# A change to a kernel

A Trainium2 kernel in raw Bass. Each change is traced through the code before it is run; then its result is given, and at the end why.

## The inputs

From the reference program:

~~~python
kernel_name = 'mk_gnn_resnorm_d1_gnn_r8_4a25e2'
_drawn_inputs = setup_inputs
def setup_inputs(seed: int=0):
    np.random.seed(seed)
    _w = jnp.asarray
    def _rec_inputs():
        import jax
        import jax.numpy as jnp
        _gk = jax.random.key(seed)
        x = -0.0005121 + 1.001 * jax.random.normal(jax.random.fold_in(_gk, 1), (12500, 64), jnp.float32)
        src = jax.random.randint(jax.random.fold_in(_gk, 2), (400000,), 0, 12500, jnp.int32)
        dst = jnp.minimum((12500 * jax.random.uniform(jax.random.fold_in(_gk, 3), (400000,)) ** 2.0).astype(jnp.int32), 99999)
        _o = jnp.argsort(dst, stable=True)
        src = src[_o]
        dst = dst[_o]
        edge_attr_64 = -8.16379e-05 + 0.999858 * jax.random.normal(jax.random.fold_in(_gk, 12), (400000, 64), jnp.float32)
        return (x, src, dst, edge_attr_64)
    x, src, dst, edge_attr_64 = _rec_inputs()
    def _L0_gnn_setup():
        import jax, jax.numpy as jnp
        import numpy as np
        N_NODES = 6250
        N_EDGES = 200000
        HID = 64
        key = jax.random.key(seed)
        ks = jax.random.split(key, 8)
        node_feat = jax.random.normal(ks[0], (N_NODES, HID), dtype=jnp.float32)
        edge_feat = jax.random.normal(ks[1], (N_EDGES, HID), dtype=jnp.float32)
        src = jax.random.randint(ks[2], (N_EDGES,), 0, N_NODES, dtype=jnp.int32)
        dst = jax.random.randint(ks[3], (N_EDGES,), 0, N_NODES, dtype=jnp.int32)
        s1 = 1.0 / np.sqrt(HID)
        s2 = 1.0 / np.sqrt(2 * HID)
        W1 = jax.random.uniform(ks[4], (HID, 2 * HID), jnp.float32, -s1, s1)
        b1 = jax.random.uniform(ks[5], (2 * HID,), jnp.float32, -s1, s1)
        W2 = jax.random.uniform(ks[6], (2 * HID, HID), jnp.float32, -s2, s2)
        b2 = jax.random.uniform(ks[7], (HID,), jnp.float32, -s2, s2)
        return {'node_feat': node_feat, 'edge_feat': edge_feat, 'src': src, 'dst': dst, 'W1': W1, 'b1': b1, 'W2': W2, 'b2': b2}
    _L0_gnn_all = _L0_gnn_setup()
    _L0_gnn_in = {k: v for k, v in _L0_gnn_all.items() if k in ('W1', 'b1', 'W2', 'b2')}
    del _L0_gnn_all
    return {'x': x, 'src': src, 'dst': dst, 'edge_attr_64': edge_attr_64, 'L0_gnn_W1': _L0_gnn_in['W1'], 'L0_gnn_b1': _L0_gnn_in['b1'], 'L0_gnn_W2': _L0_gnn_in['W2'], 'L0_gnn_b2': _L0_gnn_in['b2']}
def setup_inputs(seed=0):
    import zlib
    import numpy as np
    out = dict(_drawn_inputs(seed))
    spreads = {}
    factors = {'L0_gnn_b1': 3.143}
    for name, (base, spread) in spreads.items():
        noise = np.random.default_rng([zlib.crc32(name.encode()), seed]).standard_normal(out[name].shape)
        drawn = base * np.exp(spread * noise) if base else spread * noise
        out[name] = jnp.asarray(drawn.astype(out[name].dtype))
    for name, factor in factors.items():
        out[name] = (out[name] * factor).astype(out[name].dtype)
    return out
~~~

## The kernel

This version passes the check below. Parts that the changes do not touch are left out, as marked.

~~~python
import math
import numpy as np
from collections import namedtuple
from contextlib import ExitStack
import concourse.bass as bass
from concourse import mybir
P = 128
LN_EPS = 1e-5
PARTS = 3
TOP = 256
CROWS = 100
SLOT = 12
FINE = 16
RARE = 1e-7
Unit = namedtuple("Unit", "first width nodes block row passes")
Slot = namedtuple("Slot", "group col n width key_cols pieces")
Piece = namedtuple("Piece", "unit at cols opens closes")
def rare_above(mean, cap):
    if mean >= cap:
        return False
    term, total, k = math.exp(-mean + (cap + 1) * math.log(mean) - math.lgamma(cap + 2)), 0.0, cap + 1
    while term > 1e-30:
        total, k = total + term, k + 1
        term *= mean / k
    return total <= RARE
def plan(n_nodes, n_edges, counted, hi):
    before = lambda n: n_edges * math.sqrt(min(n, n_nodes) / n_nodes)
# ... lines 28 to 31 left out
    def runs(n, w):
        d, t = before(n + w) - before(n), 1
        while not rare_above(d, P * t - (FINE - 1)):
            t += 1
        return t
# ... lines 37 to 84 left out
def narrow_chunks(n_nodes, n_edges, chunk, wide, most):
    before = lambda n: n_edges * math.sqrt(min(n, n_nodes) / n_nodes)
    count = 0
    while count < most:
        at = chunk * (count + 1)
        node = math.ceil(n_nodes * ((at + 5.5 * math.sqrt(at * (1 - at / n_edges))) / n_edges) ** 2)
        mean = before(node + wide) - before(node + 1)
        tail = mean - chunk
        if tail <= 0 or math.exp(-tail * tail / (2 * mean)) > RARE:
            break
        count += 1
    return count
def in_sixteens(rows):
    return (0, rows // 16 * 16), (rows // 16 * 16, rows)
def within(value, top):
    return value if isinstance(value, int) else value.with_bounds(min_val=0, max_val=top)
def timeline(units, slots, groups, gathered, counted):
    cost = [x.n * (67 + 51 * x.width) + 290 for x in slots]
    S, total = len(slots), sum(cost)
    FIRST, LAST = 45.0, 20.0 + 9.4 * gathered + 1.4 * groups
# ... lines 105 to 128 left out
def build(nc, x, src, dst, edge_attr, w1, b1, w2, b2, out):
    f32, i32, i16, bf16 = mybir.dt.float32, mybir.dt.int32, mybir.dt.int16, mybir.dt.bfloat16
    f16 = mybir.dt.float16
    ALU, ACT, AX = mybir.AluOpType, mybir.ActivationFunctionType, mybir.AxisListType
    N, D = x.shape
    E = src.shape[0]
    HID = w1.shape[1]
    TILES = 5
    CHUNK = P * TILES
    NCH = E // CHUNK
    ROWS = NCH // TILES
    ROW = TILES * CHUNK
    RT = TILES * TILES
    CCH = CROWS * TILES
    GCH = NCH - CCH
    assert NCH % 2 == 1
    COUNTED = CCH * CHUNK
    assert NCH * CHUNK == E and ROWS * TILES == NCH and ROWS <= P
    SHIFT = 6
    WIN = 1 << SHIFT
    NWIN = -(-N // WIN)
    SLIM = WIN // 2
    NARROW_ROWS = narrow_chunks(N, E, CHUNK, SLIM, CCH) // TILES
    width_of = lambda kind, i: SLIM if kind == "count" and (i | 1) < NARROW_ROWS * TILES else WIN
    HI = -(-N // P)
    LOG_P = P.bit_length() - 1
    FH = 8
    FN = FH * P
    FB = N // FN
    FREST = HI - FB * FH
    LAST = N - (HI - 1) * P
    AGG = max(HI * P, N + WIN)
    assert FB % 2 == 0 and FREST == 2 and FREST * P <= 512
    FINES = ROW // FINE
    CFINE = CROWS * FINES
    UNITS, SLOTS, WINDOWS, RANGES = plan(N, E, COUNTED, HI)
    NU, NS, GROUPS = len(UNITS), len(SLOTS), len(RANGES)
    BLOCKS = UNITS[-1].block + 1
    assert UNITS[-1].first + UNITS[-1].nodes <= N and BLOCKS >= 4 and GROUPS <= P
    SPAN = max(b - a for a, b in RANGES)
    REC = 3 * FINE
    RUN = P // FINE
    PAD = max(0, max(RANGES[r // P][1] + RUN * j + RUN for r, (_, _, j) in enumerate(WINDOWS)) - CFINE)
    assert PAD <= 5 * P
    DENSE = [u for u, x in enumerate(UNITS) if max(x.passes) * P > TOP]
    single = lambda g: len({(w, j) for _, w, j in WINDOWS[g * P:g * P + P]}) == 1 and all(
        n - m == w for (m, w, _), (n, _, _) in zip(WINDOWS[g * P:g * P + P], WINDOWS[g * P + 1:g * P + P]))
    LISTED = next(g for g in range(GROUPS) if all(single(k) for k in range(g, GROUPS)))
    LIST = LISTED * P
    EVEN = [(a, b) for a in range(LISTED, GROUPS) for b in range(a + 1, GROUPS + 1)
# ... lines 179 to 181 left out
    BLOCK_UNITS = [[u for u, x in enumerate(UNITS) if x.block == b] for b in range(BLOCKS)]
    BLOCK_ROWS = [sum(UNITS[u].nodes for u in us) for us in BLOCK_UNITS]
    BLOCK_NODE = [UNITS[us[0]].first for us in BLOCK_UNITS]
    UNIT_END = {p.unit: s for s, x in enumerate(SLOTS) for p in x.pieces if p.closes}
    BLOCK_END = [UNIT_END[us[-1]] for us in BLOCK_UNITS]
    PIECES = [(s, k) for s, x in enumerate(SLOTS) for k in range(len(x.pieces))]
    SLOT_PIECES = [sum(len(x.pieces) for x in SLOTS[:s + 1]) for s in range(NS)]
    UNIT_PIECES = {SLOTS[s].pieces[k].unit: n + 1 for n, (s, k) in enumerate(PIECES)}
    BANKS = 3
    GROUP_FIRST = [next(s for s, x in enumerate(SLOTS) if x.group == g) for g in range(GROUPS)]
    GROUP_LAST = [max(s for s, x in enumerate(SLOTS) if x.group == g) for g in range(GROUPS)]
    GATHERS_AT, JOBS_AT = timeline(UNITS, SLOTS, GROUPS, GCH, CCH)
    PLACE = {(kind, i): place for jobs in JOBS_AT for place, kind, i in jobs}
    at_slots = lambda pairs: {s: [g for t, g in pairs if t == s] for s in {t for t, _ in pairs}}
    EARLY_GROUPS = 2
    later = range(EARLY_GROUPS, GROUPS)
    VISITS = [s for s in range(NS) if JOBS_AT[s]]
    TABLE_AT = {g: max([s for s in VISITS if GROUP_FIRST[g] - 11 < s < GROUP_FIRST[g] - 4] + [max(0, GROUP_FIRST[g] - 11)])
                for g in later}
    SEARCH_LOAD = at_slots([(max(0, TABLE_AT[g] - 13), g) for g in later])
    SEARCH = at_slots([(max(0, TABLE_AT[g] - 6), g) for g in later])
    SUBTRACT = at_slots([(max(0, TABLE_AT[g] - 1), g) for g in later])
    TURN_TABLE = at_slots([(TABLE_AT[g], g) for g in later])
    MULTIPLY, TURN_SUMS, ADD_SUMS = {}, {}, {}
    for b in range(BLOCKS):
        s0, s1 = BLOCK_END[b] + 2, (BLOCK_END[b + 1] - 1 if b + 1 < BLOCKS else NS)
        s0, n = min(s0, NS), max(1, s1 - s0)
        for k in range(n):
            MULTIPLY.setdefault(min(s0 + k, NS), []).append((b, HI * k // n, HI * (k + 1) // n))
        to = min(s0 + n + 2, NS)
        calm = [t for t in range(to, NS) if not any(k in TURN_TABLE for k in range(t, t + 4))]
        to = ([t for t in calm if t in VISITS and t < to + 6] + calm[:1] + [NS])[0]
        TURN_SUMS.setdefault(to, []).append(b)
        ADD_SUMS.setdefault(min(to + 3, NS), []).append(b)
    XC = PARTS * D + 1
    LAG = 4
    assert all(JOBS_AT[s][0][0] % LAG == 0 for s in VISITS)
    OSLOTS = 4
    RING = 3
    TABLES = 3
    GSLOTS, CSLOTS = 10, 6
    edge_v = edge_attr.rearrange("(c p j) f -> c p (j f)", p=P, j=TILES)
# ... lines 224 to 228 left out
    record_dram = nc.dram_tensor("edge_records", (CFINE + PAD, REC), i16, kind="Internal").ap()
    most_dram = nc.dram_tensor("fine_most", (CFINE,), i16, kind="Internal").ap()
    chunk_dram = nc.dram_tensor("chunk_rows", (2, NCH), i32, kind="Internal").ap()
    with ExitStack() as ctx:
        def sb(name, shape, dt=f32):
            return ctx.enter_context(nc.sbuf_tensor(name, shape, dt))
        def sem(name):
            return ctx.enter_context(nc.semaphore(name))
        ident = sb("ident", [P, P])
# ... lines 238 to 247 left out
        degrees = sb("degrees", [P, BLOCKS])
# ... lines 249 to 256 left out
        oh_key = [sb(f"oh_key{k}", [P, SLOT * HI], bf16) for k in range(RING)]
        tables = [sb(f"tables{k}", [P, 2 * P, 2], f16) for k in range(TABLES)]
        records = [sb(f"records{k}", [P, RUN * REC], i16) for k in range(2)]
        keys = [sb(f"keys{k}", [P, P]) for k in range(2)]
        lows = [sb(f"lows{k}", [P, P], f16) for k in range(2)]
        most_b = [sb(f"most_b{k}", [P, SPAN], i16) for k in range(2)]
        less_b = sb("less_b", [P, SPAN], bf16)
        found = [sb(f"found{k}", [P, 1]) for k in range(2)]
        run_at = [sb(f"run_at{k}", [P, 1], i32) for k in range(2)]
        node_t = sb("node_t", [P, GROUPS])
        node_key = sb("node_key", [P, GROUPS])
        run_t = sb("run_t", [P, GROUPS])
        sums = sb("sums", [P, XC])
        most = x_parts[0:ROWS, 4 * ROW:4 * ROW + FINES].bitcast(i16)
        least = sb("least", [ROWS, TILES])
        chunk_most = sb("chunk_most", [ROWS, TILES])
        span_i = sb("span_i", [ROWS, TILES], i32)
        chunk_out = sb("chunk_out", [ROWS, 2, TILES], i32)
        w1_sb = sb("w1_sb", [P, HID])
        w2_sb = sb("w2_sb", [HID, D])
        b1_sb = sb("b1_sb", [HID, 1])
        b2_all = sb("b2_all", [P, D])
        eps = sb("eps", [P, 1])
        less_top = sb("less_top", [P, 1])
        zero = sb("zero", [P, 1])
# ... lines 282 to 297 left out
        XH = HI // 2
# ... lines 299 to 310 left out
        counted_ps = ctx.enter_context(nc.psum_tensor("counted_ps", [P, 2048], f32))
# ... lines 312 to 316 left out
        chunk_ps = [ctx.enter_context(nc.psum_tensor(f"chunk_ps{k}", [P, 512], f32)) for k in range(2)]
        sums_ps = ctx.enter_context(nc.psum_tensor("sums_ps", [P, 512], f32))
        turn_ps = ctx.enter_context(nc.psum_tensor("turn_ps", [P, 512], f32))
# ... lines 320 to 331 left out
        x_pad, x_ones = sem("x_pad"), sem("x_ones")
        parted = [[sem(f"parted{h}_{k}") for k in range(PARTS)] for h in range(2)]
        rest = [sem("rest0"), sem("rest1")]
        biased = sem("biased")
        agg_zeroed, degrees_zeroed, over_zeroed = sem("agg_zeroed"), sem("degrees_zeroed"), sem("over_zeroed")
        most_in = [sem("most_in0"), sem("most_in1")]
        searched, run_ready = sem("searched"), sem("run_ready")
        records_in = [sem("records_in0"), sem("records_in1")]
        keys_ready, tables_turned, tables_copied = sem("keys_ready"), sem("tables_turned"), sem("tables_copied")
        slot_made, piece_used, iotas_set = sem("slot_made"), sem("piece_used"), sem("iotas_set")
        unit_kept, unit_checked = sem("unit_kept"), sem("unit_checked")
        block_summed, sums_copied, sums_turned = sem("block_summed"), sem("sums_copied"), sem("sums_turned")
        cin = [sem(f"cin{s}") for s in range(CSLOTS)]
        gin = [sem(f"gin{s}") for s in range(GSLOTS)]
        gathered = [sem(f"gathered{s}") for s in range(GSLOTS)]
        marked, summed, added = sem("marked"), sem("summed"), sem("added")
        signs_made, signs_summed, redo_step, redo_known = (sem("signs_made"), sem("signs_summed"), sem("redo_step"),
                                                           sem("redo_known"))
        redo_in, redo_gathered, redo_marked = sem("redo_in"), sem("redo_gathered"), sem("redo_marked")
        redo_summed, redo_added = sem("redo_summed"), sem("redo_added")
        redo_done, redo_iota = sem("redo_done"), sem("redo_iota")
        x_res_in = [sem("x_res_in0"), sem("x_res_in1")]
        (hid_summed, hid_ready, y_summed, res_ready, tot_ready, cen_ready, sq_ready, var_ready, std_ready, rstd_ready,
         out_ready) = (sem(n) for n in ("hid_summed", "hid_ready", "y_summed", "res_ready", "tot_ready", "cen_ready",
                                        "sq_ready", "var_ready", "std_ready", "rstd_ready", "out_ready"))
# ... lines 357 to 359 left out
        TURNED = {"idx": (in_chunk(src_f), [count_ps[0][:, 0:512], count_ps[0][:, 512:1024]], 4),
                  "rel": (in_chunk(rel), chunk_ps, 4)}
        def turns(name):
            _, banks, per = TURNED[name]
            for g, k in enumerate(range(0, RT, per)):
                n = min(per, RT - k)
                yield k, n, banks[g % 2][:, 0:n * ROWS].rearrange("p (k t) -> p k t", k=n)
        NTURNS = {name: len(list(turns(name))) for name in TURNED}
        ADDED = {}
# ... lines 369 to 378 left out
        ALL_ADDED = len(ADDED)
# ... lines 380 to 383 left out
        LISTS = 0
# ... lines 385 to 396 left out
        NLISTS, EVENS = 2 * len(runs_of), len(EVEN) + 1
        CONSTS = 10
        assert sum(n * t for _, n, _, t in runs_of) == LIST
        @block.sync
        def _(sp):
            for to, of, done in ((src_i, src_v, src_in), (dst_i, dst_v, dst_in)):
                for a, b in in_sixteens(ROWS):
                    sp.dma_start(to[a:b, :], of[a:b, :]).then_inc(done, 16)
            def load_gathered(k):
                s = k % GSLOTS
                sp.dma_start(gmsg[:, s * TILES * D:(s + 1) * TILES * D], edge_v[CCH + k]).then_inc(gin[s], 16)
            def load_counted(i):
                s = i % CSLOTS
                sp.dma_start(cmsg[:, s * TILES * D:(s + 1) * TILES * D], edge_v[i]).then_inc(cin[s], 16)
            def load_most(g):
                a, b = RANGES[g]
                if g >= 2:
                    sp.wait_ge(searched, g - 1)
                sp.dma_start(most_b[g % 2][:, 0:b - a],
                             most_dram[a:b].rearrange("(o n) -> o n", o=1).broadcast_to([P, b - a])).then_inc(most_in[g % 2], 16)
# ... lines 417 to 461 left out
            def load_x(b, k):
                sp.dma_start(x_res[k], x_v[:, bass.ds(within(b * FH, (FB - 1) * FH), FH), :]).then_inc(x_res_in[k], 16)
            sp.wait_ge(block_summed, BLOCKS)
            load_x(0, 0)
            load_x(1, 1)
# ... lines 467 to 477 left out
            def store(b, k):
                sp.wait_ge(out_ready, b + 1)
                sp.dma_start(out_v[:, bass.ds(within(b * FH, (FB - 1) * FH), FH), :], outb[k]).then_inc(stored[k], 16)
# ... lines 481 to 496 left out
        def _(pool):
# ... lines 498 to 500 left out
            nc.gpsimd.affine_select(out=ident[:, :], in_=ident[:, :], compare_op=ALU.not_equal, fill=1.0, base=0,
                                    pattern=[[-1, P]], channel_multiplier=1).then_inc(idents_made, 1)
            def iota(to, pattern, base, done, by_row=0):
                nc.gpsimd.iota(to, pattern=pattern, base=base, channel_multiplier=by_row,
                               allow_small_or_imprecise_dtypes=True).then_inc(done, 1)
            nc.gpsimd.memset(zeros_b[:, :], 0.0).then_inc(consts_made, 1)
            nc.gpsimd.memset(below_half[:, :], -(P - 1) / (2.0 * P)).then_inc(consts_made, 1)
# ... lines 508 to 521 left out
            nc.gpsimd.memset(signs[:, :], 0.0).then_inc(signs_made, 1)
            nc.gpsimd.memset(degrees[:, :], 0.0).then_inc(degrees_zeroed, 1)
            nc.gpsimd.memset(over[:, len(DENSE):], 0.0).then_inc(over_zeroed, 1)
            nc.gpsimd.memset(x_all[:, (HI - 1) * D:], 0.0).then_inc(x_pad, 1)
            def gather(k, j):
                t = k % GSLOTS
                if j == 0:
                    pool.wait_ge(gin[t], 16 * (k // GSLOTS + 1))
                at, of = t * TILES + j, k * TILES + j
                pool.indirect_dma_start(gmsg[:, at * D:(at + 1) * D], None, x,
                                        bass.IndirectOffsetOnAxis(ap=idx_t[:, of:of + 1], axis=0),
                                        compute_op=ALU.add).then_inc(gathered[t], 16)
            def load_records(g):
                pool.wait_ge(run_ready, g + 1)
                pool.wait_ge(records_out, 48)
                if g >= 2:
                    pool.wait_ge(tables_turned, g - 1)
                pool.indirect_dma_start(records[g % 2][:, :], None, record_dram,
                                        bass.IndirectOffsetOnAxis(ap=run_at[g % 2][:, 0:1], axis=0)
                                        ).then_inc(records_in[g % 2], 16)
# ... lines 542 to 552 left out
            with pool.If(0 < redo):
                nc.gpsimd.iota(win_start, pattern=[[WIN, NWIN]], base=0, channel_multiplier=0,
                               allow_small_or_imprecise_dtypes=True).then_inc(redo_iota, 1)
                with pool.Fori(32, 32 * NCH + 1, 32) as due:
                    pool.wait_ge(consts_made, CONSTS)
                    pool.wait_ge(redo_in, due)
                    for j in range(TILES):
                        pool.indirect_dma_start(gmsg[:, j * D:(j + 1) * D], None, x,
                                                bass.IndirectOffsetOnAxis(ap=idx_redo[:, j:j + 1], axis=0),
                                                compute_op=ALU.add).then_inc(redo_gathered, 16)
            def normalize(b, k, n=FH, first=False):
                pool.wait_ge(rstd_ready, b + 1)
                if not first:
                    pool.wait_ge(stored[k], b * 8 - 8 * k)
                nc.gpsimd.tensor_tensor(outb[k][:, 0:n, :], cen[k][:, 0:n, :],
                                        rstd[k][:, 0:n].unsqueeze(2).broadcast_to([P, n, D]),
                                        ALU.mult).then_inc(out_ready, 1)
            def bias(b, k, n=FH):
                pool.wait_ge(x_res_in[k], b * 8 + (16 - 8 * k) if n == FH else b * 8 + 32)
                nc.gpsimd.tensor_tensor(x_res[k][:, 0:n, :], x_res[k][:, 0:n, :],
                                        b2_all[:, :].unsqueeze(1).broadcast_to([P, n, D]), ALU.add).then_inc(biased, 1)
            pool.wait_ge(weights_in, 80)
            bias(0, 0)
# ... lines 576 to 589 left out
        def _(act):
            act.wait_ge(consts_made, CONSTS)
            nc.scalar.copy(lists[:, 3 * ROW:], zeros_b[:, 0:1].broadcast_to([P, AGG - 3 * ROW])).then_inc(agg_zeroed, 1)
            act.wait_ge(src_in, 32)
            nc.scalar.activation(hi, src_i[0:CROWS, :], ACT.Identity, bias=below_half[0:CROWS, 0:1],
                                 scale=1.0 / P).then_inc(src_scaled, 1)
            nc.scalar.copy(src_f, src_i).then_inc(src_copied, 1)
            def part(h, k):
                if k == 0:
                    act.wait_ge(x_in, 32)
                else:
                    act.wait_ge(rest[h], k)
                nc.scalar.copy(x_part(h, k),
                               x_half[h].rearrange("p (h f) -> p h f", h=XH)).then_inc(parted[h][k], 1)
            for g, (k, n, ps) in enumerate(turns("idx")):
                act.wait_ge(turned["idx"], g + 1)
                nc.scalar.copy(idx_t[:, :].rearrange("p (t k) -> p k t", k=RT)[:, k:k + n, :],
                               ps[:, :, CROWS:ROWS]).then_inc(taken["idx"], 1)
            for g, (k, n, ps) in enumerate(turns("rel")):
                act.wait_ge(turned["rel"], g + 1)
                nc.scalar.copy(rel_t[:, :].rearrange("p (t k) -> p k t", k=RT)[:, k:k + n, :], ps).then_inc(taken["rel"], 1)
            act.wait_ge(records_made, 2)
            act.wait_ge(rel_made, 1)
            act.wait_ge(src_copied, 1)
            nc.scalar.copy(lists[:, 0:2 * ROW], zeros_b[:, 0:1].broadcast_to([P, 2 * ROW])).then_inc(agg_zeroed, 1)
            def copy_tables(g):
                act.wait_ge(tables_turned, g + 1)
                if g >= TABLES:
                    act.wait_ge(slot_made, GROUP_LAST[g - TABLES] + 1)
                nc.scalar.activation(tables[g % TABLES][:, :, :], turn_ps[:, 0:2 * P].unsqueeze(2).broadcast_to([P, 2 * P, 2]),
                                     ACT.Relu, bias=zero[:, 0:1]).then_inc(tables_copied, 1)
            for g in range(EARLY_GROUPS):
                copy_tables(g)
            act.wait_ge(most_out, 32)
            act.wait_ge(chunk_made, 2)
            for h in range(2):
                part(h, 0)
            nc.scalar.copy(x_cols[:, :, PARTS * D], ones_b[:, 0:HI]).then_inc(x_ones, 1)
            def keep_unit(u):
                unit = UNITS[u]
                act.wait_ge(piece_used, UNIT_PIECES[u])
                if u == BLOCK_UNITS[unit.block][0]:
                    if unit.block == 0:
                        act.wait_ge(records_out, 48)
                    elif unit.block == 1:
                        for h in range(2):
                            act.wait_ge(parted[h][PARTS - 1], 1)
                    else:
                        act.wait_ge(block_summed, unit.block - 1)
                ps = unit_ps[u % BANKS][:, 0:unit.nodes * HI]
                to = counts[unit.block % 2][:, :].rearrange("p (h r) -> p h r", r=P)[:, :, unit.row:unit.row + unit.nodes]
                nc.scalar.copy(to, ps.rearrange("p (n h) -> p h n", h=HI)).then_inc(unit_kept, 1)
                if u in DENSE:
                    act.wait_ge(unit_kept, u + 1)
                    k = DENSE.index(u)
                    nc.scalar.activation(ps, ps, ACT.Relu, bias=less_top[:, 0:1],
                                         accum_out=over[:, k:k + 1]).then_inc(unit_checked, 1)
            def copy_sums(b):
                n = BLOCK_ROWS[b]
                act.wait_ge(block_summed, b + 1)
                if b >= 1:
                    act.wait_ge(sums_turned, b)
                else:
                    act.wait_ge(degrees_zeroed, 1)
                nc.scalar.copy(degrees[0:n, b:b + 1], sums_ps[0:n, XC - 1:XC])
                nc.scalar.copy(sums[0:n, 0:XC - 1], sums_ps[0:n, 0:XC - 1]).then_inc(sums_copied, 1)
            for s in range(NS + 1):
                for g in TURN_TABLE.get(s, []):
                    copy_tables(g)
                for piece in SLOTS[s].pieces if s < NS else ():
                    if piece.closes:
                        keep_unit(piece.unit)
                if s in (4, 8):
                    k = s // 4
                    for h in range(2):
                        part(h, k)
                for b, _, upto in MULTIPLY.get(s, []):
                    if upto == HI:
                        copy_sums(b)
            act.wait_ge(weights_in, 80)
            def relu(b, k, n=FH, first=False):
                act.wait_ge(hid_summed, b + 1)
                if not first:
                    act.wait_ge(y_summed, b - 1)
                nc.scalar.activation(hid[k][:, 0:n * P], count_ps[k][:, 0:n * P], ACT.Relu,
                                     bias=b1_sb[:, 0:1]).then_inc(hid_ready, 1)
            def square(b, k, n=FH):
                act.wait_ge(cen_ready, b + 1)
                nc.scalar.activation(sq[k][:, 0:n, :], cen[k][:, 0:n, :], ACT.Square).then_inc(sq_ready, 1)
            def root(b, k, n=FH):
                act.wait_ge(var_ready, b + 1)
                nc.scalar.activation(std[k][:, 0:n], var[k][:, 0:n], ACT.Sqrt, bias=eps[:, 0:1],
                                     scale=1.0 / D).then_inc(std_ready, 1)
# ... lines 683 to 697 left out
        def _(dve):
            chain = [0]
            def link(ins):
                chain[0] += 1
                ins.then_inc(step, 1)
                dve.wait_ge(step, chain[0])
            fine = lambda a: a.rearrange("t (b e) -> t b e", e=FINE)
            dve.wait_ge(idents_made, 2)
            nc.vector.tensor_copy(ident_h[:, :], ident[:, :]).then_inc(idents_made, 1)
            dve.wait_ge(consts_made, CONSTS)
            nc.vector.tensor_copy(key_pairs, iota_key[:, :].bitcast(f32)).then_inc(iotas_set, 1)
# ... lines 709 to 714 left out
            nc.vector.scalar_tensor_tensor(out=record_out[:, :, FINE:FINE + FINE // 2].bitcast(f16), in0=fine(hi), scalar=-float(P),
                                           in1=fine(src_i[0:CROWS, :]), op0=ALU.mult, op1=ALU.add).then_inc(records_made, 1)
            dve.wait_ge(lists_moved, 32)
            for k in range(2):
                nc.vector.tensor_copy(list_f[k], list_i[k]).then_inc(list_read, 1)
            nc.vector.scalar_tensor_tensor(out=record_out[:, :, 0:FINE], in0=fine(dst_i[0:CROWS, :]), scalar=float(HI),
                                           in1=fine(hi), op0=ALU.mult, op1=ALU.add).then_inc(records_made, 1)
            dve.wait_ge(list_turned, 1)
            dve.wait_ge(evens_made, EVENS)
            nc.vector.tensor_copy(node_t[:, 0:LISTED], turn_ps[:, 0:LISTED]).then_inc(list_kept, 1)
            nc.vector.tensor_copy(run_t[:, 0:LISTED], turn_ps[:, P:P + LISTED]).then_inc(list_kept, 1)
            dve.wait_ge(list_kept, 2)
            nc.vector.tensor_scalar(node_key[:, :], node_t[:, :], float(HI), -1.0, ALU.mult, ALU.add).then_inc(list_kept, 1)
            dve.wait_ge(list_kept, 3)
            def search(g):
                a, b = RANGES[g]
                dve.wait_ge(most_in[g % 2], 16 * (g // 2 + 1))
                nc.vector.tensor_scalar(less_b[:, 0:b - a], most_b[g % 2][:, 0:b - a], node_t[:, g:g + 1], 0.0, ALU.is_lt,
                                        ALU.add, accum_out=found[g % 2][:, 0:1]).then_inc(searched, 1)
                dve.wait_ge(searched, g + 1)
                if g >= 2:
                    dve.wait_ge(records_in[g % 2], 16 * (g // 2))
                nc.vector.scalar_tensor_tensor(out=run_at[g % 2][:, :], in0=found[g % 2][:, :], scalar=float(a),
                                               in1=run_t[:, g:g + 1], op0=ALU.add, op1=ALU.add).then_inc(run_ready, 1)
            def subtract(g):
                dve.wait_ge(records_in[g % 2], 16 * (g // 2 + 1))
                if g >= 2:
                    dve.wait_ge(tables_turned, g - 1)
                low = records[g % 2][:, :].bitcast(f16).rearrange("p (b k) -> p b k", k=REC)[:, :, 2 * FINE:REC]
                nc.vector.tensor_copy(lows[g % 2][:, :].rearrange("p (b e) -> p b e", e=FINE), low).then_inc(keys_ready, 1)
                of = records[g % 2][:, :].bitcast(f32).rearrange("p (b k) -> p b k", k=REC // 2)[:, :, 0:FINE]
                nc.vector.tensor_scalar(keys[g % 2][:, :].rearrange("p (b e) -> p b e", e=FINE), of, node_key[:, g:g + 1],
                                        float(8 * HI), ALU.subtract, ALU.min).then_inc(keys_ready, 1)
            for g in range(EARLY_GROUPS):
                search(g)
# ... lines 750 to 771 left out
            def mark(pair):
                (place, kind, i), n = pair[0], len(pair) * TILES
                c, w = i if kind == "count" else CCH + i, width_of(kind, i)
                if place >= 2 * OSLOTS:
                    dve.wait_ge(summed, place - 2 * OSLOTS + 2)
                nc.vector.tensor_tensor(
                    onehot[place // 2 % OSLOTS][:, 0:n * w].rearrange("p (j n) -> p j n", j=n),
                    node_ps[:, 0:w].unsqueeze(1).broadcast_to([P, n, w]),
                    rel_t[:, c * TILES:c * TILES + n].unsqueeze(2).broadcast_to([P, n, w]),
                    ALU.is_equal).then_inc(marked, 1)
            JOB = {place: (kind, i) for jobs in JOBS_AT for place, kind, i in jobs}
            at_regs = {kind: [dve.alloc_register(f"at_{kind}{k}") for k in range(TILES)] for kind in ("gather", "count")}
            def add(place):
                kind, i = JOB[place]
                if i % TILES == 0:
                    row = (i if kind == "count" else CCH + i) // TILES
                    dve.load(at_regs[kind], chunk_out[row:row + 1, 1, :])
                at = dve.snap(at_regs[kind][i % TILES], min_val=0, max_val=N - 1)
                before = ADDED_BEFORE["chunk", place]
                dve.wait_ge(summed, min(place | 1, NCH - 1) + 1)
                if before:
                    dve.wait_ge(added, before)
                w = width_of(kind, i)
                to = halves[place % 2][:, bass.ds(at, w)]
                nc.vector.tensor_tensor(to, to, chunk_ps[place // 2 % 2][place % 2 * D:(place % 2 + 1) * D, 0:w],
                                        ALU.add).then_inc(added, 1)
            def add_sums(b):
                n, first = BLOCK_ROWS[b], BLOCK_NODE[b]
                dve.wait_ge(sums_turned, b + 1)
                if ADDED_BEFORE["block", b]:
                    dve.wait_ge(added, ADDED_BEFORE["block", b])
                to = halves[0][:, first:first + n]
                nc.vector.tensor_tensor(to, to, turn_ps[0:D, 256:256 + n], ALU.add).then_inc(added, 1)
            def make_slot(s):
                slot = SLOTS[s]
                n, w = slot.n, slot.key_cols
                dve.wait_ge(tables_copied, slot.group + 1)
                if s >= RING:
                    dve.wait_ge(piece_used, SLOT_PIECES[s - RING])
# ... lines 811 to 820 left out
            def take_part(h, k):
                dve.wait_ge(parted[h][k], 1)
                left = x_half[h].rearrange("p (h f) -> p h f", h=XH)
                nc.vector.tensor_tensor(left, left, x_part(h, k), ALU.subtract).then_inc(rest[h], 1)
            for s in range(NS + 1):
                for q in range(0, len(JOBS_AT[s]), 4):
                    quad = JOBS_AT[s][q:q + 4]
                    for place, _, _ in quad:
                        if place >= LAG:
                            add(place - LAG)
                    for k in range(0, len(quad), 2):
                        mark(quad[k:k + 2])
                if s == NS:
                    for place in range(NCH - LAG, NCH):
                        add(place)
                for g in SEARCH.get(s, []):
                    search(g)
                for g in SUBTRACT.get(s, []):
                    subtract(g)
                for b in ADD_SUMS.get(s, []):
                    add_sums(b)
                if s in (3, 7):
                    k = s // 4
                    for h in range(2):
                        take_part(h, k)
                if s < NS:
                    make_slot(s)
            dve.wait_ge(unit_kept, NU)
            dve.wait_ge(unit_checked, len(DENSE))
            dve.wait_ge(wide_seen, 1)
            dve.wait_ge(sums_copied, BLOCKS)
            dve.wait_ge(signs_made, 2)
            nc.vector.tensor_reduce(signs[:, 0:1], degrees[:, :], axis=AX.X, op=ALU.add).then_inc(signs_made, 1)
            nc.vector.tensor_reduce(signs[:, 1:2], over[:, :], axis=AX.X, op=ALU.max).then_inc(signs_made, 1)
            nc.vector.tensor_reduce(signs[0:ROWS, 2:3], chunk_out[:, 0, :], axis=AX.X, op=ALU.max).then_inc(signs_made, 1)
            dve.wait_ge(signs_summed, 1)
            nc.vector.tensor_scalar(signs_row[:, 0:1], sums_ps[0:1, 256:257], float(COUNTED), None,
                                    ALU.not_equal).then_inc(redo_step, 1)
            nc.vector.tensor_reduce(signs_row[:, 1:2], sums_ps[0:1, 257:259], axis=AX.X, op=ALU.add).then_inc(redo_step, 1)
            dve.wait_ge(redo_step, 2)
            nc.vector.tensor_tensor(signs_row[:, 2:3], signs_row[:, 0:1], signs_row[:, 1:2], ALU.add).then_inc(redo_step, 1)
            dve.wait_ge(redo_step, 3)
            nc.vector.tensor_scalar(redo_i[:, :], signs_row[:, 2:3], 1.0, None, ALU.min).then_inc(redo_known, 1)
            dve.wait_ge(redo_known, 1)
            redo = dve.value_load(redo_i[0:1, 0:1], min_val=0, max_val=1)
            more = dve.alloc_register("extra_windows")
            extra_regs, least_regs = [dve.alloc_register("extra")], [dve.alloc_register("least")]
            with dve.If(0 < redo):
# ... lines 869 to 874 left out
                with dve.Fori(0, NCH) as c:
# ... lines 876 to 879 left out
                    with dve.Fori(0, extra + 1) as w:
                        due = dve.snap(more, min_val=1, max_val=NCH * NWIN)
                        nc.vector.scalar_tensor_tensor(
# ... lines 883 to 885 left out
                            in1=rel_t[:, bass.ds(c * TILES, TILES)].unsqueeze(2).broadcast_to([P, TILES, WIN]),
                            op0=ALU.add, op1=ALU.is_equal).then_inc(redo_marked, 1)
                        dve.wait_ge(redo_summed, due)
                        to = halves[0][:, bass.ds((first_at + w * WIN).with_bounds(min_val=0, max_val=N - 1), WIN)]
                        nc.vector.tensor_tensor(to, to, chunk_ps[0][0:D, 0:WIN], ALU.add).then_inc(redo_added, 1)
                        dve.wait_ge(redo_added, due)
                        dve.reg_add(more, more, 1)
                    nc.vector.memset(signs_row[:, 3:4], 0.0).then_inc(redo_done, 1)
            def center(b, k, n=FH):
                dve.wait_ge(y_summed, b + 1)
                dve.wait_ge(biased, b + 1)
                y = chunk_ps[k][:, 0:n * D].rearrange("p (h f) -> p h f", h=n)
                nc.vector.tensor_tensor(res[k][:, 0:n, :], y, x_res[k][:, 0:n, :], ALU.add).then_inc(res_ready, 1)
                dve.wait_ge(res_ready, b + 1)
                nc.vector.tensor_reduce(tot[k][:, 0:n], res[k][:, 0:n, :], axis=AX.X, op=ALU.add).then_inc(tot_ready, 1)
                dve.wait_ge(tot_ready, b + 1)
                nc.vector.scalar_tensor_tensor(
                    out=cen[k][:, 0:n, :], in0=tot[k][:, 0:n].unsqueeze(2).broadcast_to([P, n, D]),
                    scalar=-1.0 / D, in1=res[k][:, 0:n, :], op0=ALU.mult, op1=ALU.add).then_inc(cen_ready, 1)
            def variance(b, k, n=FH):
                dve.wait_ge(sq_ready, b + 1)
                nc.vector.tensor_reduce(var[k][:, 0:n], sq[k][:, 0:n, :], axis=AX.X, op=ALU.add).then_inc(var_ready, 1)
            def invert(b, k, n=FH):
                dve.wait_ge(std_ready, b + 1)
                nc.vector.reciprocal(rstd[k][:, 0:n], std[k][:, 0:n]).then_inc(rstd_ready, 1)
            def recenter(b, k, n=FH):
                dve.wait_ge(out_ready, b - 1)
                center(b, k, n)
# ... lines 914 to 928 left out
        def _(pe):
            pe.wait_ge(idents_made, 2)
            def turn(name):
                flat, _, _ = TURNED[name]
                for g, (k, n, ps) in enumerate(turns(name)):
                    if g >= 2:
                        pe.wait_ge(taken[name], g - 1)
                    for i in range(n):
                        s, j = divmod(k + i, TILES)
                        tr = nc.tensor.transpose(ps[:, i, :], flat[0:ROWS, s, j, :], ident[0:ROWS, 0:ROWS])
                    tr.then_inc(turned[name], 1)
# ... lines 940 to 948 left out
            def turn_table(g, added_sums=0):
                pe.wait_ge(keys_ready, 2 * g + 2)
                pe.wait_ge(idents_made, 3)
                if g:
                    pe.wait_ge(tables_copied, g)
                if added_sums:
                    pe.wait_ge(added, added_sums)
                nc.tensor.transpose(turn_ps[:, 0:P], keys[g % 2][:, :], ident[:, :])
                nc.tensor.matmul(turn_ps[:, P:2 * P], lows[g % 2][:, :], ident_h[:, :], start=True, stop=True).then_inc(tables_turned, 1)
            for g in range(EARLY_GROUPS):
                turn_table(g)
            pe.wait_ge(taken["rel"], NTURNS["rel"])
            pe.wait_ge(taken["idx"], NTURNS["idx"])
            def rows_of(place, kind, i):
                if kind == "count":
                    s = i % CSLOTS
                    pe.wait_ge(cin[s], 16 * (i // CSLOTS + 1))
                    return [cmsg[:, s * TILES * D:(s + 1) * TILES * D]]
                s = i % GSLOTS
                pe.wait_ge(gathered[s], 16 * TILES * (i // GSLOTS + 1))
                return [gmsg[:, s * TILES * D:(s + 1) * TILES * D]]
            def products(pair):
# ... lines 971 to 976 left out
                for n in range(max(len(x) for x in steps)):
                    for half, (place, kind, i) in enumerate(pair):
                        if n < len(steps[half]):
                            (of, j), w = steps[half][n], width_of(kind, i)
                            mm = nc.tensor.matmul(chunk_ps[place // 2 % 2][half * D:(half + 1) * D, 0:w], of[:, j * D:(j + 1) * D],
                                                  onehot[place // 2 % OSLOTS][:, (half * TILES + j) * w:(half * TILES + j + 1) * w], start=(n == 0),
                                                  stop=(n + 1 == len(steps[half])))
                mm.then_inc(summed, len(pair))
            def count_piece(s, k):
                slot, piece = SLOTS[s], SLOTS[s].pieces[k]
# ... lines 987 to 993 left out
                for i, col in enumerate(piece.cols):
                    n = piece.at + i
                    mm = nc.tensor.matmul(unit_ps[u % BANKS][:, col:col + slot.key_cols],
                                          oh_lo[s % RING][:, n * P:(n + 1) * P],
                                          oh_key[s % RING][:, n * slot.key_cols:(n + 1) * slot.key_cols],
                                          start=(piece.opens and i == 0), stop=False, skip_group_check=True)
                mm.then_inc(piece_used, 1)
            def multiply(b, h0, h1):
                n = BLOCK_ROWS[b]
                if h0 == 0:
                    for h in range(2):
                        pe.wait_ge(parted[h][PARTS - 1], 1)
                    pe.wait_ge(x_ones, 1)
                    pe.wait_ge(unit_kept, BLOCK_UNITS[b][-1] + 1)
                    if b:
                        pe.wait_ge(sums_copied, b)
                for h in range(h0, h1):
                    mm = nc.tensor.matmul(sums_ps[0:n, 0:XC], counts[b % 2][:, h * P:h * P + n],
                                          x_parts[:, h * XC:(h + 1) * XC], start=(h == 0), stop=(h == HI - 1))
                if h1 == HI:
                    mm.then_inc(block_summed, 1)
            def turn_sums(b, tables_due):
                n = BLOCK_ROWS[b]
                pe.wait_ge(sums_copied, b + 1)
                pe.wait_ge(tables_copied, tables_due)
                if b:
                    pe.wait_ge(added, ADDED["block", b - 1])
                for k in range(PARTS):
                    mm = nc.tensor.matmul(turn_ps[0:D, 256:256 + n], sums[0:n, k * D:(k + 1) * D], ident[0:n, 0:n],
                                          start=(k == 0), stop=(k == PARTS - 1))
                mm.then_inc(sums_turned, 1)
            tables_due, last_turned = EARLY_GROUPS, None
            for s in range(NS + 1):
                for k in range(0, len(JOBS_AT[s]), 2):
                    products(JOBS_AT[s][k:k + 2])
                late = {b for b, _, _ in MULTIPLY.get(s, [])}
                for b in TURN_SUMS.get(s, []):
                    if b not in late:
                        turn_sums(b, tables_due)
                        last_turned = b
                for g in TURN_TABLE.get(s, []):
                    turn_table(g, 0 if last_turned is None else ADDED["block", last_turned])
                    tables_due = g + 1
# ... lines 1037 to 1049 left out
            pe.wait_ge(signs_made, 5)
            nc.tensor.matmul(sums_ps[0:1, 256:259], ones_f[:, :], signs[:, :], start=True, stop=True).then_inc(signs_summed, 1)
            pe.wait_ge(redo_known, 1)
            redo = pe.value_load(redo_i[0:1, 0:1], min_val=0, max_val=1)
            more = pe.alloc_register("extra_windows_pe")
            extra_reg = [pe.alloc_register("extra_pe")]
            with pe.If(0 < redo):
                pe.reg_mov(more, 1)
                pe.wait_ge(chunk_rows_in, 32)
                with pe.Fori(0, NCH) as c:
# ... lines 1060 to 1062 left out
                    with pe.Fori(0, extra + 1) as w:
                        pe.wait_ge(redo_marked, pe.snap(more, min_val=1, max_val=NCH * NWIN))
                        for j in range(TILES):
                            mm = nc.tensor.matmul(chunk_ps[0][0:D, 0:WIN], gmsg[:, j * D:(j + 1) * D],
                                                  onehot[0][:, j * WIN:(j + 1) * WIN], start=(j == 0), stop=(j == TILES - 1))
                        mm.then_inc(redo_summed, 1)
                        pe.reg_add(more, more, 1)
                pe.wait_ge(redo_done, NCH + 1)
                nc.tensor.matmul(sums_ps[:, 0:1], ones_b[:, :], ones_b[:, 0:1], start=True, stop=True)
            def hidden(b, k, n=FH, first=False):
                if not first:
                    pe.wait_ge(hid_ready, b - 1)
                for o in range(0, n * P, 512):
                    m = min(512, n * P - o)
                    mm = nc.tensor.matmul(count_ps[k][:, o:o + m], w1_sb[:, :], lists[:, bass.ds(within(b * FN + o, AGG - m), m)],
                                          start=True, stop=True)
                mm.then_inc(hid_summed, 1)
            def project(b, k, n=FH, first=False):
                pe.wait_ge(hid_ready, b + 1)
                if not first:
                    pe.wait_ge(res_ready, b - 1)
                for i in range(n):
                    mm = nc.tensor.matmul(chunk_ps[k][:, i * D:(i + 1) * D], hid[k][:, i * P:(i + 1) * P], w2_sb[:, :],
                                          start=(i == 0), stop=(i == n - 1), skip_group_check=True)
                mm.then_inc(y_summed, 1)
            hidden(0, 0, first=True)
            hidden(1, 1, first=True)
# ... lines 1090 to 1101 left out
INPUTS = ["x", "src", "dst", "edge_attr_64", "L0_gnn_W1", "L0_gnn_b1", "L0_gnn_W2", "L0_gnn_b2"]
def kernel(**inputs):
# ... lines 1104 to 1107 left out
    for name in INPUTS:
        a = np.ascontiguousarray(inputs[name])
        arrays[f"in_{name}"] = a
        args.append(nc.dram_tensor(f"in_{name}", a.shape, mybir.dt.from_np(a.dtype), kind="ExternalInput").ap())
    shape = inputs["x"].shape
    args.append(nc.dram_tensor("out_nodes", shape, mybir.dt.float32, kind="ExternalOutput").ap())
# ... lines 1114 to 1117 left out
~~~

## The check

Each version is built for the chip and then run in the instruction-level simulator with its race detector on. The run must end, and the outputs must be finite and agree with the reference within bounds. A version can fail by a data race, a semaphore race, a deadlock, NaN or inf, wrong values, a read of memory that it has not written, or a refusal by the build. The simulator fills memory that was never written with NaN and refuses most reads of bytes that still belong to an earlier tile.

## Change 1, to the kernel above

~~~diff
--- before.py
+++ after.py
@@ -8,7 +8,7 @@
 LN_EPS = 1e-5
 PARTS = 3
 TOP = 256
-CROWS = 100
+CROWS = 97
 SLOT = 12
 FINE = 16
 RARE = 1e-7
@@ -202,13 +202,14 @@
     SEARCH = at_slots([(max(0, TABLE_AT[g] - 6), g) for g in later])
     SUBTRACT = at_slots([(max(0, TABLE_AT[g] - 1), g) for g in later])
     TURN_TABLE = at_slots([(TABLE_AT[g], g) for g in later])
-    MULTIPLY, TURN_SUMS, ADD_SUMS = {}, {}, {}
+    MULTIPLY, ADD_PARTS, TURN_SUMS, ADD_SUMS = {}, {}, {}, {}
     for b in range(BLOCKS):
         s0, s1 = BLOCK_END[b] + 2, (BLOCK_END[b + 1] - 1 if b + 1 < BLOCKS else NS)
         s0, n = min(s0, NS), max(1, s1 - s0)
         for k in range(n):
             MULTIPLY.setdefault(min(s0 + k, NS), []).append((b, HI * k // n, HI * (k + 1) // n))
-        to = min(s0 + n + 2, NS)
+        ADD_PARTS.setdefault(min(s0 + n + 2, NS), []).append(b)
+        to = min(s0 + n + 3, NS)
         calm = [t for t in range(to, NS) if not any(k in TURN_TABLE for k in range(t, t + 4))]
         to = ([t for t in calm if t in VISITS and t < to + 6] + calm[:1] + [NS])[0]
         TURN_SUMS.setdefault(to, []).append(b)
@@ -266,7 +267,7 @@
         node_t = sb("node_t", [P, GROUPS])
         node_key = sb("node_key", [P, GROUPS])
         run_t = sb("run_t", [P, GROUPS])
-        sums = sb("sums", [P, XC])
+        sums = sb("sums", [P, D])
         most = x_parts[0:ROWS, 4 * ROW:4 * ROW + FINES].bitcast(i16)
         least = sb("least", [ROWS, TILES])
         chunk_most = sb("chunk_most", [ROWS, TILES])
@@ -341,6 +342,7 @@
         slot_made, piece_used, iotas_set = sem("slot_made"), sem("piece_used"), sem("iotas_set")
         unit_kept, unit_checked = sem("unit_kept"), sem("unit_checked")
         block_summed, sums_copied, sums_turned = sem("block_summed"), sem("sums_copied"), sem("sums_turned")
+        degrees_kept, parts_added = sem("degrees_kept"), sem("parts_added")
         cin = [sem(f"cin{s}") for s in range(CSLOTS)]
         gin = [sem(f"gin{s}") for s in range(GSLOTS)]
         gathered = [sem(f"gathered{s}") for s in range(GSLOTS)]
@@ -644,15 +646,12 @@
                     k = DENSE.index(u)
                     nc.scalar.activation(ps, ps, ACT.Relu, bias=less_top[:, 0:1],
                                          accum_out=over[:, k:k + 1]).then_inc(unit_checked, 1)
-            def copy_sums(b):
+            def keep_degrees(b):
                 n = BLOCK_ROWS[b]
                 act.wait_ge(block_summed, b + 1)
-                if b >= 1:
-                    act.wait_ge(sums_turned, b)
-                else:
+                if b == 0:
                     act.wait_ge(degrees_zeroed, 1)
-                nc.scalar.copy(degrees[0:n, b:b + 1], sums_ps[0:n, XC - 1:XC])
-                nc.scalar.copy(sums[0:n, 0:XC - 1], sums_ps[0:n, 0:XC - 1]).then_inc(sums_copied, 1)
+                nc.scalar.copy(degrees[0:n, b:b + 1], sums_ps[0:n, XC - 1:XC]).then_inc(degrees_kept, 1)
             for s in range(NS + 1):
                 for g in TURN_TABLE.get(s, []):
                     copy_tables(g)
@@ -665,7 +664,7 @@
                         part(h, k)
                 for b, _, upto in MULTIPLY.get(s, []):
                     if upto == HI:
-                        copy_sums(b)
+                        keep_degrees(b)
             act.wait_ge(weights_in, 80)
             def relu(b, k, n=FH, first=False):
                 act.wait_ge(hid_summed, b + 1)
@@ -795,6 +794,17 @@
                 to = halves[place % 2][:, bass.ds(at, w)]
                 nc.vector.tensor_tensor(to, to, chunk_ps[place // 2 % 2][place % 2 * D:(place % 2 + 1) * D, 0:w],
                                         ALU.add).then_inc(added, 1)
+            def add_parts(b):
+                n = BLOCK_ROWS[b]
+                part = lambda k: sums_ps[0:n, k * D:(k + 1) * D]
+                dve.wait_ge(block_summed, b + 1)
+                if b:
+                    dve.wait_ge(sums_turned, b)
+                nc.vector.tensor_copy(sums[0:n, :], part(0)).then_inc(parts_added, 1)
+                dve.wait_ge(parts_added, 2 * b + 1)
+                nc.vector.tensor_tensor(sums[0:n, :], sums[0:n, :], part(1), ALU.add).then_inc(parts_added, 1)
+                dve.wait_ge(parts_added, 2 * b + 2)
+                nc.vector.tensor_tensor(sums[0:n, :], sums[0:n, :], part(2), ALU.add).then_inc(sums_copied, 1)
             def add_sums(b):
                 n, first = BLOCK_ROWS[b], BLOCK_NODE[b]
                 dve.wait_ge(sums_turned, b + 1)
@@ -837,8 +847,11 @@
                     search(g)
                 for g in SUBTRACT.get(s, []):
                     subtract(g)
-                for b in ADD_SUMS.get(s, []):
-                    add_sums(b)
+                for b in sorted({*ADD_PARTS.get(s, []), *ADD_SUMS.get(s, [])}):
+                    if b in ADD_PARTS.get(s, []):
+                        add_parts(b)
+                    if b in ADD_SUMS.get(s, []):
+                        add_sums(b)
                 if s in (3, 7):
                     k = s // 4
                     for h in range(2):
@@ -848,7 +861,7 @@
             dve.wait_ge(unit_kept, NU)
             dve.wait_ge(unit_checked, len(DENSE))
             dve.wait_ge(wide_seen, 1)
-            dve.wait_ge(sums_copied, BLOCKS)
+            dve.wait_ge(degrees_kept, BLOCKS)
             dve.wait_ge(signs_made, 2)
             nc.vector.tensor_reduce(signs[:, 0:1], degrees[:, :], axis=AX.X, op=ALU.add).then_inc(signs_made, 1)
             nc.vector.tensor_reduce(signs[:, 1:2], over[:, :], axis=AX.X, op=ALU.max).then_inc(signs_made, 1)
@@ -1007,6 +1020,7 @@
                     pe.wait_ge(unit_kept, BLOCK_UNITS[b][-1] + 1)
                     if b:
                         pe.wait_ge(sums_copied, b)
+                        pe.wait_ge(degrees_kept, b)
                 for h in range(h0, h1):
                     mm = nc.tensor.matmul(sums_ps[0:n, 0:XC], counts[b % 2][:, h * P:h * P + n],
                                           x_parts[:, h * XC:(h + 1) * XC], start=(h == 0), stop=(h == HI - 1))
@@ -1018,10 +1032,7 @@
                 pe.wait_ge(tables_copied, tables_due)
                 if b:
                     pe.wait_ge(added, ADDED["block", b - 1])
-                for k in range(PARTS):
-                    mm = nc.tensor.matmul(turn_ps[0:D, 256:256 + n], sums[0:n, k * D:(k + 1) * D], ident[0:n, 0:n],
-                                          start=(k == 0), stop=(k == PARTS - 1))
-                mm.then_inc(sums_turned, 1)
+                nc.tensor.matmul(turn_ps[0:D, 256:256 + n], sums[0:n, :], ident[0:n, 0:n], start=True, stop=True).then_inc(sums_turned, 1)
             tables_due, last_turned = EARLY_GROUPS, None
             for s in range(NS + 1):
                 for k in range(0, len(JOBS_AT[s]), 2):
~~~

### Trace

1. The hunks in order.
 - `CROWS = 100` becomes 97. This moves CCH, GCH, COUNTED, CFINE, record sizes, the plan and the timeline.
 - `ADD_PARTS` is added at `min(s0 + n + 2, NS)`, and the turn search starts one slot later, at `s0 + n + 3`.
 - `sums` shrinks from [P, 193] to [P, 64].
 - Semaphores `degrees_kept` and `parts_added` are new.
 - ScalarE's `copy_sums` becomes `keep_degrees`, which reads sums_ps column 192.
 - VectorE gains `add_parts`, which reads sums_ps columns 0:192 and writes `sums`.
 - The VectorE slot loop merges ADD_PARTS and ADD_SUMS.
 - The sign section waits on `degrees_kept` instead of `sums_copied`.
 - `multiply` also waits on `degrees_kept`.
 - `turn_sums` becomes a single matmul.

2. CROWS. E = 400000 and CHUNK = 640, so NCH = 625, ROWS = 125, ROW = 3200. CCH goes from 500 to 485 and GCH from 125 to 140. COUNTED = 485*640 = 310400. Does CROWS = 97 break a partition rule? `hi` is `[0:CROWS]` and `src_i[0:CROWS, :]` starts at partition 0, so 97 partitions is a legal count. The idx copy reads `ps[:, :, CROWS:ROWS]`, a free-dim slice of 28 columns; idx_t viewed with `(t k)`, k = 25, needs 28*25 = 700 columns = GCH*TILES. Its allocation is hidden, but it can only follow from GCH.

3. DMAs of records. `pool.wait_ge(records_out, 48)` expects three DMAs. With `in_sixteens(rows)` for 97 the split is (0,96) and (96,97): two pieces. For 100 it was (0,96) and (96,100), also two. The count of 48 thus stays the same if in_sixteens supplies two and the pad one; the record writes themselves are not printed. CFINE = 97*200 = 19400. `most_out` at 32 is likewise consistent with two pieces.

4. Pairing of jobs. `width_of` uses `(i | 1) < NARROW_ROWS * TILES`. CCH was even (500) and is now 485, odd; GCH was 125, odd, and is now 140, even. NCH = 625 is odd, as asserted. `mark(pair)` takes c, w from pair[0] and covers n = len(pair)*TILES columns, `rel_t[:, c * TILES:c * TILES + n]`. So a pair must be two consecutive chunks of one kind. If the count kind has 485 jobs, its last (484) must stand alone; a pair 484/gather would use c = 484 and rel columns of chunk 485, which is gather 0. Before, gather 124 was the odd one. Who pairs? `timeline(UNITS, SLOTS, GROUPS, GCH, CCH)` assigns jobs in `lines 105 to 128 left out`.

5. What do the printed lines demand of it? `place` parities: `chunk_ps[place // 2 % 2]`, half by place % 2; `dve.wait_ge(summed, min(place | 1, NCH - 1) + 1)` with NCH - 1 = 624 says only place 624 may be alone. So the singleton must be last in place. Previously the last was gather 124 (GCH odd). Now the odd one is count 484. If timeline always ends with a gather, a pair (count 484, gather 0) or a misordered pair appears. `JOBS_AT[s]` loops `range(0, len(quad), 2)`, `mark(quad[k:k+2])`. The order depends on timeline, unseen. In the final visit at NS, quads are emitted of 4 and the last of 1. A timeline which sorts kinds by readiness in pairs of two would have to handle the short pair.

6. Further check on the narrow pair. `width_of("count", i)`: for i = 484, (484|1) = 485, against NARROW_ROWS*TILES. With cap CCH = 485, narrow_chunks returns at most 485, NARROW_ROWS ≤ 97. For late chunks, tail = mean - 640 with a window of 32 nodes: edges per node at fraction f of edges are E/(2N*sqrt(f))... before(n)=E*sqrt(n/N), derivative E/(2*sqrt(nN)), sqrt(n/N) = f, giving E/(2N f) = 16/f. At f = 0.776, 31 nodes give 640, at the limit of tail ≤ 0. The test needs exp(-tail²/(2 mean)) ≤ 1e-7, tail ≈ 5.7*sqrt(mean) ≈ 160, so mean ≈ 800 and f ≈ 0.62, near chunk 385. So the narrow limit lies well below 484 and the cap is not active. Chunk 484 is WIN wide, as gather chunks are; even a mixed pair would have equal widths.

7. Would a mixed pair (count 484, gather 0) be wrong? mark: c = 484, w = 64, rel columns 2420 to 2430; gather 0 is chunk CCH + 0 = 485, columns 2425 to 2430. That is precisely the consecutive chunk, so it is correct. `add` uses each JOB's own kind: for gather, row = (485 + 0)//5 = 97, loaded when i % TILES == 0, register i % 5, aligned because CCH is a multiple of 5. A mixed pair of count 484 and some other gather would be wrong, but gather jobs run interleaved. Whether timeline leaves count 484 last cannot be read.

8. Clue on parity. `assert NCH % 2 == 1` with CCH = CROWS*5: the author asserts only the total is odd, which admits either kind odd. LAG assert: `all(JOBS_AT[s][0][0] % LAG == 0 for s in VISITS)` guards place alignment at build. Nothing printed settles the pairing; the verdict does not rest on it.

9. `add_parts` legality. tensor_copy reads PSUM once; each tensor_tensor has in0 = sums in SBUF and in1 = part(k) in PSUM, so one PSUM input, allowed by the Trainium skill's PSUM page. Partitions 0:n throughout. Same-engine read-after-write is covered by `parts_added` 2b+1 and 2b+2. b = 0: 1, 2. b = 1: 3, 4. Increments follow on one queue, each awaited, so values are exact. The third add increments `sums_copied` to b+1.

10. PSUM bank conflict. sums_ps is one bank. After `block_summed` b+1, ScalarE reads column 192 in `keep_degrees` and VectorE reads columns 0:64 in `add_parts`. Both wait for `block_summed, b + 1`. Does anything order them? keep_degrees is issued at the slot s where `upto == HI`, i.e. s0+n-1; add_parts at s0+n+2 on VectorE. The skill's PSUM page says ScalarE-read with VectorE-read of one bank and quadrant collides, disjoint columns included. Ordering could be transitive: VectorE before add_parts at slot t has executed make_slot(t-1), which waits `piece_used` of SLOT_PIECES[t-1-RING] = t-4 = s0+n-2. ScalarE's keep_unit gates PE via unit_kept with three banks, so PE's pieces wait for earlier keep_units only; keep_unit after keep_degrees in ScalarE order is for a unit closing at a slot ≥ s0+n, and VectorE never waits for it there. `tables_copied` for a group copied after is not waited for there either. So no line directly orders VectorE's read after ScalarE's. Is it treated as a conflict by the checker? Reads on the same bytes are not a data race; the columns differ and both are reads.

11. Compare such read pairs in the passing code. VectorE's `add` reads chunk_ps while ScalarE does not touch it then. turn_ps: ScalarE's `copy_tables` reads turn_ps[:, 0:256] after tables_turned, while VectorE's `add_sums` reads turn_ps[0:D, 256:...] after sums_turned. turn_table waits `added` for the last turned block, so the table copy follows that add; turn_sums waits `tables_copied, tables_due`, so the add follows the copy. That pair is fully ordered, with explicit lines, so the passing code avoids read-read overlap in a bank. In the new code, `keep_degrees` versus `add_parts` has no such line. With both released by `block_summed`, timing decides: VectorE is the busy engine, two slots or more later, while ScalarE's tiny copy may sit behind keep_units. For the last block, s1 = NS and s0+n+2 is clamped: `min(..., NS)` = NS. MULTIPLY ends at NS-1 or NS; at s = NS VectorE runs the remaining adds first, then add_parts.

12. Semaphore order for multiply(b+1): it waits sums_copied b+1 and degrees_kept b+1, so both readers finish before PE overwrites. add_parts(b) waits sums_turned b so `sums` is free. turn_sums(b) waits sums_copied b+1. The slot of add_parts precedes turn_sums by at least one, except clamped at NS. At NS: does VectorE's add_sums(b-1) block before add_parts(b)? The sorted loop handles b ascending, with add_parts(b) then add_sums(b); PE at NS turns the blocks not in `late`, then multiplies, then turns the late ones. add_parts(b) needs sums_turned b, turned earlier or in the same order. Next, multiply(b+1) begins at BLOCK_END[b+1]+2, whereas add_parts(b) is at most BLOCK_END[b+1]+1 when n = s1-s0 ≥ 1 — s0+n+2 = BLOCK_END[b+1]+1. PE at +2 waits for it, and VectorE's make_slot up to there depends only on earlier PE slots. No cycle. But at +1 add_parts(b) needs sums_turned b, i.e. turn_sums(b-1), whose slot may be delayed by calm/VISITS up to 6 and more; PE reaches it at about BLOCK_END[b]+2+6+. With short blocks it could lie beyond, yet the old ScalarE wait had the same shape.

13. Values. Adding three parts in fp32 gives the sum of the partial products; the matmul with ident in fp32 preserves it. Degrees, the only sign input from that side, wait on degrees_kept. PE's signs matmul at sums_ps 256:259 waits signs_made 5, before which VectorE no longer waits for sums_copied = BLOCKS; but the VectorE queue issued add_parts and add_sums(last), which waits sums_turned, itself after sums_copied. Closed.

14. Weighing. Deadlock, values and legality close on printed lines. The open finding is the sums_ps bank, read by ScalarE and VectorE without order. The riskiest access is `part(0)` in add_parts beside `keep_degrees`. It touches disjoint columns and comes three slots later than the ScalarE job, thousands of cycles, so actual overlap is improbable on the simulated schedule, and two reads leave no bytes in dispute. The pairing of count 484 is the second risk, consistent if it meets gather 0 or stands last. The forecast leans to a pass, with the bank conflict as the likeliest failure.

Verdict before the run: it passes the check (chance of passing: 62 in 100).

### Result

The version failed with a data race.

~~~text
PsumBankConflict: PSUM bank conflict (core 0): DVE READ(sums_ps) and the earlier Activation READ(sums_ps) both use PSUM bank 6, partitions 0-31, and nothing orders them: the earlier instruction is Activation instruction #103 and engine DVE is only synchronized with Activation instructions through #100.
Prior Instruction I-4376 : ACT TensorCopy wait:S[degrees_zeroed]>=1 out=[dt.float32@degrees_set:[[60, 125], [1, 1]]] in=[dt.float32@sums_ps_set+192:[[512, 125], [1, 1]]]  update:S[degrees_kept]++1
Current Instruction I-9375 : DVE TensorCopy wait:S[block_summed]>=1 out=[dt.float32@sums_set:[[64, 125], [1, 64]]] in=[dt.float32@sums_ps_set:[[512, 125], [1, 64]]]  update:S[parts_added]++1
~~~

## Trying a fix

Step 10: VectorE's `part(0)` copy waits `block_summed` at 1; ScalarE's #103, the `degrees_kept` copy of `sums_ps` column 192, is known only through #100. Both read bank 6, partitions 0-31. `add_parts(b)` must wait for `degrees_kept` b + 1; that orders all three VectorE reads.

~~~diff
--- before.py
+++ after.py
@@ -799,4 +799,5 @@
                 part = lambda k: sums_ps[0:n, k * D:(k + 1) * D]
                 dve.wait_ge(block_summed, b + 1)
+                dve.wait_ge(degrees_kept, b + 1)
                 if b:
                     dve.wait_ge(sums_turned, b)
~~~

The wait puts every VectorE read of a block after ScalarE's read; the next block's matmuls already wait for `sums_copied` and `degrees_kept`. `keep_degrees(b)` sits at an earlier or, when clamped, the same slot and needs nothing from `add_parts(b)`, so no cycle appears. No memory is added. The main remaining risk is a fault beyond block 0 that the first one hid, likely in the left-out pairing of the now odd 485 counted chunks. Chance of passing: 82 in 100.

The patched version passed the check.

The run confirms that the added wait closes the reported conflict and that no further fault shows in this check; the patched version was not run on a chip. The patch cures the fault: VectorE's reads start only after ScalarE's own read is complete. It rules out an overlap that the hardware does not allow, and it gives up no part of the change. The forecast's pairing risk was a guess at left-out lines; no fault of that kind appeared.

## Why change 1 failed

The rule that decides the case is in the Trainium skill's PSUM page: two engines that access one bank and quadrant at the same time collide, two reads and disjoint columns included. Before the change, `copy_sums` made both copies on ScalarE's one queue, so no second engine read the result.

On a chip an overlap raises `PSUM_COLLISION` and mostly returns wrong data. Whether the two reads would overlap here, several slots apart by issue, is not run; the missing order is a real hazard.

The trace in hindsight. Step 10 found the pair and correctly said that "no line directly orders VectorE's read after ScalarE's". It then asked "Is it treated as a conflict by the checker?" and answered wrongly: "Reads on the same bytes are not a data race; the columns differ and both are reads." Step 14 repeated the error: "actual overlap is improbable on the simulated schedule, and two reads leave no bytes in dispute".

The assumptions were that distance in slots counts as order and that reads cannot conflict. The page cited in step 10 includes reads against reads, and step 11 had even shown that the passing code orders such reads in `turn_ps` by explicit waits.

Step 4 was also too strict in saying that a pair must be of one kind and that count 484 must stand alone: as step 7 found, count 484 may be paired with gather 0, whose `rel_t` columns come next.

To carry over. When a change lets a second engine read a PSUM bank, in a quadrant that the first also reads, after the same semaphore that releases the first, look for an order that rests on one reader's own completion, by a direct wait or through a chain of waits. Slot distance and disjoint columns do not replace it, even for two reads.
